# A change to a kernel

A Trainium2 kernel in raw Bass. Each change is traced through the code before it is run; then its result is given, and at the end why.

## The inputs

From the reference program:

~~~python
kernel_name = 'mk_early_fusion_d1_tok_img1024_r4_6d58b0'
~~~

The reference program's inputs, by name, type and shape:

~~~text
x: float32 [64, 3, 96, 96]
txt: float32 [64, 32, 256]
L0_tok_W: float32 [256, 768]
L0_tok_b: float32 [256]
L0_tok_cls_token: float32 [1, 1, 256]
L0_tok_pos_embedding: float32 [1, 37, 256]
L0_attn_Wqkv: float32 [256, 768]
L0_attn_bqkv: float32 [768]
L0_attn_Wout: float32 [256, 256]
L0_attn_bout: float32 [256]
L0_ffn_wg: float32 [256, 8]
L0_ffn_w1: float32 [8, 256, 1024]
L0_ffn_b1: float32 [8, 1024]
L0_ffn_w2: float32 [8, 1024, 256]
L0_ffn_b2: float32 [8, 256]
~~~

## The kernel

This version passes the check below. Parts that the changes do not touch are left out, as marked.

~~~python
from contextlib import ExitStack
import numpy as np
import concourse.bass as bass
from concourse import mybir
F32 = mybir.dt.float32
F16 = mybir.dt.float16
BF16 = mybir.dt.bfloat16
I32 = mybir.dt.int32
U32 = mybir.dt.uint32
ALU = mybir.AluOpType
ACT = mybir.ActivationFunctionType
AX = mybir.AxisListType.X
P = 128
# ... lines 14 to 22 left out
N = B * SEQ
G = 5
NG = -(-N // (P * G))
NT = NG * G
NPAD = NT * P
LAST = N - (NT - 1) * P
E, TOP, HID = 8, 2, 1024
CAP = -(-TOP * N // E)
NS = -(-CAP // P)
CH = 3
ST = NS // CH
NM = HID // P
XW = D + TOP
# ... lines 36 to 40 left out
KEY = NS * E
def after(engine, sem, value):
    if not isinstance(value, int) or value > 0:
        engine.wait_ge(sem, value)
def there(i):
    return not isinstance(i, int) or 0 <= i < NT
def group_there(c):
    return not isinstance(c, int) or 0 <= c < NG
def apart(engine):
    engine.nop(nofuse=True)
class Own:
    def __init__(self, engine, sem):
        self.engine, self.sem, self.base, self.n = engine, sem, 0, 0
    def step(self, base):
        self.base, self.n = base, 0
# ... lines 56 to 58 left out
    def mark(self, instruction):
        instruction.then_inc(self.sem, 1)
        self.n += 1
    def wait(self):
        self.engine.wait_ge(self.sem, self.base + self.n)
def build(nc, x, txt, tok_w, tok_b, cls, pos, wqkv, bqkv, wout, bout, wg, w1, b1, w2, b2, out):
    ctx = ExitStack()
    with ctx:
        def sb(name, shape, dt=F32):
            return ctx.enter_context(nc.sbuf_tensor(name, shape, dt))
        def sem(name):
            return ctx.enter_context(nc.semaphore(name))
# ... lines 71 to 105 left out
        rows = [region_i[:, 0:NS * XW].rearrange("p (j d) -> p j d", d=XW),
                region_q[:, 4 * HW:4 * HW + NS * XW].rearrange("p (j d) -> p j d", d=XW)]
# ... lines 108 to 116 left out
        ones_b = sb("ones_b", [P, P], BF16)
        ones_h = sb("ones_h", [P, P], F16)
        zero_h = sb("zero_h", [P, 2 * TOP * KEY], F16)
        ones_f = sb("ones_f", [P, 1])
        lane = sb("lane", [P, P])
        keys = sb("keys", [P, KEY])
        slot = sb("slot", [P, KEY])
        tile_no = sb("tile_no", [P, NT])
        number = sb("number", [P, 1])
        trash = sb("trash", [P, 1])
# ... lines 127 to 151 left out
        x2 = [x2_even[:, :, :], pat[:, 0:G * D].rearrange("p (t d) -> p t d", d=D)]
        w_cols = sb("w_cols", [P, G, TOP])
        lg = sb("lg", [P, G, E])
        lg2 = sb("lg2", [P, G, E])
        same = sb("same", [P, G, E])
        m12 = sb("m12", [P, G, 2])
        er = sb("er", [P, G, TOP])
        pick = sb("pick", [P, G, TOP * E], BF16)
        cum = sb("cum", [P, G + 1, TOP * E], BF16)
        ex = sb("ex", [P, G, E + 1])
        ssum = sb("ssum", [P, G])
        gp = sb("gp", [P, G, TOP])
        gt = sb("gt", [P, G])
        pm = sb("pm", [P, G, TOP * E])
        posn = sb("posn", [P, G, TOP])
        hi_i = sb("hi_i", [P, G, TOP], I32)
        lo_f = sb("lo_f", [P, G, TOP])
        bad = sb("bad", [P, G, TOP])
        key = sb("key", [P, G, TOP])
        hot_lo = sb("hot_lo", [P, G * TOP, P], BF16)
        hot_key = sb("hot_key", [P, G * TOP, KEY], BF16)
# ... lines 173 to 183 stand in the diff
        to_e = sb("to_e", [P, 2, NS], U32)
        b2_b = sb("b2_b", [P, 2, D])
        ws = sb("ws", [P, 2, NS])
        wtmp = sb("wtmp", [P, 2, NS])
        xt_h, xt_l = (v.rearrange("p s (k n) -> p s k n", k=ND) for v in (pat_h, pat_l))
        hf = x2_even[:, 0:3, :].rearrange("p t d -> p (t d)").rearrange("p (s n) -> p s n", s=2)
        b2w = sb("b2w", [P, 2, D])
        y_sb = sb("y_sb", [P, 3, D])
        bank = [ctx.enter_context(nc.psum_tensor(f"bank{k}", [P, 512], F32)) for k in range(8)]
        (raw_in, raw2_in, consts, qkv_hi, qkv_lo, pos_sum, row0_sum, txt_out, cls_out, pad_out,
         pool_own, dve_own, act_own) = (sem(n) for n in (
             "raw_in", "raw2_in", "consts", "qkv_hi", "qkv_lo", "pos_sum", "row0_sum", "txt_out", "cls_out",
             "pad_out", "pool_own", "dve_own", "act_own"))
        pos_in = [sem(f"pos_in{t}") for t in range(NTX)]
        row0_in = sem("row0_in")
        patch_out = [sem(f"patch_out{t}") for t in range(NTX)]
        x_in = [sem(f"x_in{t}") for t in range(NTX)]
        tk_patch, tk_turned, tk_hi, tk_lo, tk_prod, tk_row, b1_turned, b1_ok = (sem(n) for n in (
            "tk_patch", "tk_turned", "tk_hi", "tk_lo", "tk_prod", "tk_row", "b1_turned", "b1_ok"))
        (h_in, a_var, a_rstd, a_xn, a_turned, a_hi, a_lo, a_q, a_kv, a_qsq, a_v, a_rk, a_kvp, a_nq, a_acc, a_nqc) = (
            sem(n) for n in ("h_in", "a_var", "a_rstd", "a_xn", "a_turned", "a_hi", "a_lo", "a_q", "a_kv", "a_qsq",
                             "a_v", "a_rk", "a_kvp", "a_nq", "a_acc", "a_nqc"))
        kv_hi, kv_ready, rq_ready = (sem(n) for n in ("kv_hi", "kv_ready", "rq_ready"))
        (b_kvb, b_qk, b_qhi, b_qlo, b_prod, b_hb, b_h2, b_var, b_rstd, b_xn, b_turned, b_xt, b_logit, b_lg, b_pick,
         b_rank, b_ex_in, b_ex, b_w, b_hot, b_inv, out_in, rows_out_a) = (sem(n) for n in (
             "b_kvb", "b_qk", "b_qhi", "b_qlo", "b_prod", "b_hb", "b_h2", "b_var", "b_rstd", "b_xn", "b_turned",
             "b_xt", "b_logit", "b_lg", "b_pick", "b_rank", "b_ex_in", "b_ex", "b_w", "b_hot", "b_inv",
             "out_in", "rows_out_a"))
        w_out = sem("w_out")
        b_key = sem("b_key")
# ... lines 214 to 219 stand in the diff
        got = [[sem(f"got{s}_{g}") for g in range(CH)] for s in range(2)]
        (idx_ok, e_turned, e_xhi, e_xlo, e_up, e_gelu, e_hhi, e_hlo, e_down, e_y, added) = (sem(n) for n in (
            "idx_ok", "e_turned", "e_xhi", "e_xlo", "e_up", "e_gelu", "e_hhi", "e_hlo", "e_down", "e_y", "added"))
        def tile(region, i):
            return region[:, i, :] if isinstance(i, int) else region[:, bass.ds(i, 1), :].rearrange("p a d -> p (a d)")
        def gathered(e, s):
            return ((e - s) // 2 + 1) * ST * 16 if isinstance(e, int) else (e - s + 2) * (ST * 8)
        block = ctx.enter_context(nc.Block())
        NF = 2 * (2 + NTX * HP)
        NX = NTX * HP
        @block.sync
        def _(sp):
            def load_x(t):
                for hh in range(2):
                    src = x[:, :, (2 * t + hh) * PATCH:(2 * t + hh + 1) * PATCH, :].rearrange("b c i w -> b c (i w)")
                    dst = x_sb[hh * B:(hh + 1) * B, t].rearrange("p c i w j -> p c (i w j)")
                    sp.dma_start(dst, src).then_inc(x_in[t], 16)
            def load_pos(t):
                for hh in range(2):
                    first = 1 + (2 * t + hh) * HP
                    sp.dma_start(pos_b[hh * B:(hh + 1) * B, t].rearrange("p w d -> p (w d)"),
                                 pos[0, first:first + HP, :].rearrange("w d -> (w d)").partition_broadcast(B)).then_inc(pos_in[t], 16)
            def one(v, e):
                return v[e] if isinstance(e, int) else v[bass.ds(e, 1)].squeeze(0)
# ... lines 244 to 288 left out
            with sp.Fori(0, NG) as c:
# ... lines 290 to 302 left out
            sp.nop().then_inc(w_out, 1)
            rows_of(0, 0)
            with sp.Fori(0, (NG - 1) // 2) as k:
# ... lines 306 to 309 left out
            weights_of(NG - 1)
            def feed(e, s):
# ... lines 312 to 317 left out
                after(sp, e_y, e * NS - NS)
                apart(sp)
                sp.wait_ge(b2_in, e * 16)
                apart(sp)
                sp.dma_start(b2_b[:, s, :], b2_of(e).partition_broadcast(P)).then_inc(b2_in, 16)
            feed(1, 1)
            with sp.Fori(0, (E - 2) // 2) as k:
                feed(k * 2 + 2, 0)
                feed(k * 2 + 3, 1)
        @block.gpsimd
        def _(pool):
            own = Own(pool, pool_own)
            pool.memset(zeros, 0.0).then_inc(consts, 1)
            own(pool.memset(ident[:, :], 0.0))
            own(pool.affine_select(out=ident[:, :], in_=ident[:, :], compare_op=ALU.not_equal, fill=1.0,
                                   base=0, pattern=[[-1, P]], channel_multiplier=1))
            pool.memset(ones_h[:, :], 1.0)
            pool.memset(zero_h[:, :], 0.0)
            pool.memset(ones_f[:, :], 1.0)
            pool.memset(half[:, :], -0.5)
            pool.memset(minus[:, :], -1.0)
            pool.memset(eps[:, :], EPS)
            own(pool.memset(ones_b[:, :], 1.0))
            own(pool.affine_select(out=upper[:, :], in_=ones_b[:, :], compare_op=ALU.is_gt, fill=0.0,
# ... lines 342 to 351 stand in the diff
            pool.memset(cum[:, :, :], 0.0).then_inc(consts, 1)
            for t in range(NTX):
                pool.wait_ge(pos_in[t], 48 if t == 0 else 32)
                pool.tensor_tensor(pos_b[:, t], pos_b[:, t], tokb_b.unsqueeze(1).to_broadcast([P, HP, D]), ALU.add).then_inc(pos_sum, 1)
                if t == 0:
                    pool.wait_ge(row0_in, 32)
                    pool.tensor_tensor(cls_b, cls_b, pos0_b, ALU.add).then_inc(row0_sum, 1)
            ind_2 = ind.rearrange("p i (r b) -> p i r b", r=2)
            pool.memset(ind, 1.0)
            own(pool.memset(ind_t, 1.0))
            own(pool.affine_select(out=ind_2, in_=ind_2, compare_op=ALU.is_ge, fill=0.0, base=-P,
                                   pattern=[[P, NT + 1], [0, 2], [-SEQ, B]], channel_multiplier=1))
            own(pool.affine_select(out=ind_2, in_=ind_2, compare_op=ALU.is_ge, fill=0.0, base=P + SEQ - 1,
                                   pattern=[[-P, NT + 1], [0, 2], [SEQ, B]], channel_multiplier=-1))
            for s in range(2):
                part = ind_t[s * B:(s + 1) * B, :]
                own(pool.affine_select(out=part, in_=part, compare_op=ALU.is_ge, fill=0.0, base=0,
                                       pattern=[[1, NPAD]], channel_multiplier=-SEQ))
                own(pool.affine_select(out=part, in_=part, compare_op=ALU.is_ge, fill=0.0, base=SEQ - 1,
                                       pattern=[[-1, NPAD]], channel_multiplier=SEQ))
            pool.nop().then_inc(consts, 1)
            def group_scale(c):
                pool.wait_ge(a_var, c + 1)
                pool.tensor_tensor(rstd[:, :], veps[:, :], half[:, 0:G], ALU.pow).then_inc(a_rstd, 1)
            def low_kvp(i, s):
                pool.wait_ge(a_kvh, i + 1)
                after(pool, a_acc, i - 1)
                pool.tensor_tensor(kvp_l[:, s, :], kvp[:, s, :], kvp_h[:, s, :], ALU.subtract).then_inc(a_kvl, 1)
            def project(c, half_0):
                for t in range(G):
                    i = c * G + t
                    if there(i - 1):
# ... lines 384 to 386 left out
                    if t == 2 and there(i + G):
# ... lines 388 to 390 left out
                    pool.tensor_tensor(tile(h_all, i), tile(h_all, i), bout_b[:, :], ALU.add).then_inc(b_hb, 1)
            group_scale(0)
            project(0, 0)
            with pool.Fori(0, (NG - 3) // 2) as k:
                project(k * 2 + 1, 1)
                project(k * 2 + 2, 0)
            project(NG - 2, 1)
            project(NG - 1, 0)
# ... lines 399 to 401 left out
            pool.tensor_scalar(rq[:, :], rq[:, :], 1.0 / SCALE, None, ALU.mult).then_inc(rq_ready, 1)
            def low_qk(i, s):
                pool.wait_ge(b_qhi, i + 1)
                after(pool, b_prod, i - 1)
                pool.tensor_tensor(xl[:, s, :], sq[:, s, :], xh[:, s, :], ALU.subtract).then_inc(b_qlo, 1)
            def attend(c, half_0, base):
                own.step(base)
                for t in range(G):
                    i = c * G + t
                    if there(i + 2):
                        low_qk(i + 2, (half_0 + t) % 2)
                    pool.wait_ge(b_var, i + 1)
                    pool.tensor_tensor(nmr[:, t:t + 1], mv[:, t, 0:1], minus[:, :], ALU.mult)
                    own(pool.tensor_tensor(veps[:, t:t + 1], mv[:, t, 1:2], eps[:, :], ALU.add))
                    own(pool.tensor_tensor(rstd[:, t:t + 1], veps[:, t:t + 1], half[:, 0:1], ALU.pow))
                    pool.tensor_tensor(nmr[:, t:t + 1], nmr[:, t:t + 1], rstd[:, t:t + 1], ALU.mult).then_inc(b_rstd, 1)
            PA = 2 * G
            n1 = own.n
            low_qk(0, 0)
            low_qk(1, 1)
            attend(0, 0, n1)
            with pool.Fori(0, (NG - 3) // 2) as k:
                attend(k * 2 + 1, 1, k * 2 * PA + (n1 + PA))
                attend(k * 2 + 2, 0, k * 2 * PA + (n1 + 2 * PA))
            attend(NG - 2, 1, n1 + (NG - 2) * PA)
            attend(NG - 1, 0, n1 + (NG - 1) * PA)
            n1 += NG * PA
            def pull(e, s):
                apart(pool)
                for j in range(NS):
                    m = min(P, CAP - j * P)
# ... lines 433 to 446 stand in the diff
            def expert(e, s, last):
                if not last:
                    after(pool, e_turned, e * NS)
                    after(pool, added, e * NS * 16)
                    pool.tensor_copy(from_e[:, 1 - s, :], from_i[:, bass.ds((e + 1) * NS, NS)])
                    own(pool.tensor_copy(to_e[:, 1 - s, :], to_i[:, bass.ds((e + 1) * NS, NS)]))
                    pull(e + 1, 1 - s)
                for j in range(NS):
                    m = min(P, CAP - j * P)
                    pool.wait_ge(e_y, e * NS + j + 1)
                    after(pool, added, (e * NS + j) * 16)
                    apart(pool)
                    pool.indirect_dma_start(out=out, out_offset=bass.IndirectOffsetOnAxis(ap=to_e[0:m, s, j:j + 1], axis=0),
                                            in_=y_sb[0:m, j % 3, :], in_offset=None, compute_op=ALU.add
                                            ).then_inc(added, 16)
            own.step(n2)
            expert(0, 0, False)
            n3 = n2 + own.n
            with pool.Fori(0, (E - 2) // 2) as k:
                own.step(k * 2 + n3)
                expert(k * 2 + 1, 1, False)
                expert(k * 2 + 2, 0, False)
            expert(E - 1, 1, True)
            pool.wait_ge(added, 16 * NS * E)
        @block.scalar
        def _(act):
# ... lines 473 to 478 left out
            for r in (0, 32):
                act.dma_start(bq_raw[r:r + 1, :], bqkv[0:D].unsqueeze(0)).then_inc(raw2_in, 16)
# ... lines 481 to 487 left out
            def high(f):
                act.wait_ge(tk_turned, f + 1)
                step, part = f // 2, f % 2
                src = bank[f % 4][:, 0:3 * P]
                if step < 2:
                    dst = tokw_h[:, 3 * part:3 * part + 3, step * P:(step + 1) * P]
                    act.activation(dst, src.rearrange("p (k n) -> p k n", k=3), ACT.Copy, scale=SCALE).then_inc(tk_hi, 1)
                else:
                    s = step - 2
# ... lines 497 to 530 left out
            def project(c, half_0):
                for t in range(G):
                    i = c * G + t
                    s = (half_0 + t) % 2
                    if there(i + 1):
                        high_x(i + 1, 1 - s)
                    if there(i - 1):
# ... lines 538 to 551 left out
            with act.Fori(0, (NG - 3) // 2) as k:
                project(k * 2 + 1, 1)
                project(k * 2 + 2, 0)
            project(NG - 2, 1)
            project(NG - 1, 0)
# ... lines 557 to 563 left out
            def times_token(c, ts):
                for t in ts:
# ... lines 566 to 568 left out
                    two = slice(t * TOP, (t + 1) * TOP)
                    act.activation(hot_token[:, two, 0, :], hot_key[:, two, :], ACT.Copy,
                                   scale=tile_no[:, i:i + 1] if isinstance(i, int) else tile_no[:, bass.ds(i, 1)])
                    act.activation(hot_token[:, two, 1, :], hot_key[:, two, :], ACT.Copy,
                                   scale=number[:, :]).then_inc(b_key, 1)
            def attend(c, half_0, pairs):
                for t in range(G):
# ... lines 576 to 579 left out
                    if there(i + 2):
# ... lines 581 to 585 left out
                    if there(i - 1):
# ... lines 587 to 593 left out
                    if there(i - 2):
# ... lines 595 to 604 left out
            with act.Fori(1, (NG - 1) // 2) as k:
                attend(k * 2, 0, k)
                attend(k * 2 + 1, 1, k)
            for c in range(NG - 1, NG + 2):
                attend(c, c % 2, c // 2)
            def expert(e, s, last):
                for g in range(CH):
                    w = min(ST * P, CAP - g * ST * P)
                    u = e * CH + g
                    v = (s + g) % 2
                    for j in range(ST):
# ... lines 616 to 625 left out
                        if j == 1 and g == 2 and not last:
                            after(act, e_down, e * NS)
                            split_w2(e + 1, 1 - s)
                    for m in range(NM):
# ... lines 630 to 633 left out
                        bcol = b1_cols[:, m:m + 1] if isinstance(e, int) and e == 0 else b1_cols[:, bass.ds(e * NM + m, 1)]
# ... lines 635 to 642 left out
        def _(dve):
            own = Own(dve, dve_own)
            own(dve.memset(bq_raw, 0.0))
            dve.nop().then_inc(qkv_lo, 1)
            def low(f):
                act_done = f + 1
                dve.wait_ge(tk_hi, act_done)
                step, part = f // 2, f % 2
                src = bank[f % 4][:, 0:3 * P]
                if step < 2:
                    o = tokw_l[:, 3 * part:3 * part + 3, step * P:(step + 1) * P]
                    i1 = tokw_h[:, 3 * part:3 * part + 3, step * P:(step + 1) * P]
                    dve.scalar_tensor_tensor(o, src.rearrange("p (k n) -> p k n", k=3), SCALE, i1,
                                             ALU.mult, ALU.subtract).then_inc(tk_lo, 1)
                else:
                    s = step - 2
                    after(dve, tk_prod, s - 1)
                    cut = slice(part * 3 * P, (part + 1) * 3 * P)
                    dve.tensor_tensor(pat_l[:, s % 2, cut], src, pat_h[:, s % 2, cut], ALU.subtract).then_inc(tk_lo, 1)
            def row(s):
# ... lines 663 to 668 left out
                dve.scalar_tensor_tensor(store[:, t % 2, w, :], bank[4 + s % 2][:, 0:D], 1.0 / SCALE, pos_b[:, t, w, :],
                                         ALU.mult, ALU.add).then_inc(tk_row, 1)
            for f in range(8):
                low(f)
            for s in range(NX):
                if s == NX - 6:
                    dve.wait_ge(qkv_hi, 1)
                    dve.scalar_tensor_tensor(qkv_l[:, :, :], qkv_raw, SCALE, qkv_h[:, :, :], ALU.mult, ALU.subtract)
                if s == NX - 5:
                    dve.scalar_tensor_tensor(wo_l[:, :, :], wo_raw, SCALE, wo_h[:, :, :], ALU.mult, ALU.subtract)
                    dve.scalar_tensor_tensor(bq_hl[32:33, :], bq_raw[32:33, :], SCALE, bq_hl[32:33, :],
                                             ALU.mult, ALU.subtract).then_inc(qkv_lo, 1)
# ... lines 681 to 684 left out
            def split_w1(e, s):
                dve.wait_ge(w1_hi, e + 1)
                dve.scalar_tensor_tensor(w1l[s], w1_raw, SCALE, w1h[s], ALU.mult, ALU.subtract).then_inc(w1_lo, 1)
            def split_w2(e, s):
                dve.wait_ge(w2_hi, e + 1)
                dve.scalar_tensor_tensor(w2l[s], w2_raw, SCALE, w2h[s], ALU.mult, ALU.subtract).then_inc(w2_lo, 1)
# ... lines 691 to 699 left out
            def variance(last):
                own(last)
                apart(dve)
                for t in range(G):
                    last = dve.bn_aggr(mv[:, t, :], stats[:, t, :])
                own(last)
                dve.tensor_scalar(veps[:, :], mv[:, :, 1], EPS, None, ALU.add).then_inc(a_var, 1)
            def normal(i, t, s):
                after(dve, a_turned, i - 1)
                dve.tensor_scalar(xn[:, s, :], tile(h_all, i), mv[:, t, 0:1], rstd[:, t:t + 1],
                                  ALU.subtract, ALU.mult).then_inc(a_xn, 1)
            def low_x(i, s):
                dve.wait_ge(a_hi, i + 1)
                after(dve, a_q, i - 1)
                dve.tensor_tensor(xl[:, s, :], bank[s][:, 0:D], xh[:, s, :], ALU.subtract).then_inc(a_lo, 1)
            def project(c, half_0, base):
                own.step(base)
                for t in range(G):
                    i = c * G + t
                    s = (half_0 + t) % 2
                    if there(i + 1):
                        low_x(i + 1, 1 - s)
                    if there(i + 2):
# ... lines 723 to 733 stand in the diff
                            variance(last)
            def product(i, t, s):
                dve.wait_ge(a_rk, i + 1)
                after(dve, a_kvl, i - 1)
                dve.scalar_tensor_tensor(kvp[:, s, :], kvb[s][:, 0:D], rk[:, t:t + 1], kvb[s][:, D:2 * D],
                                         ALU.mult, ALU.mult).then_inc(a_kvp, 1)
            variance(statistics(0, range(G)))
            dve.wait_ge(a_rstd, 1)
            normal(0, 0, 0)
            normal(1, 1, 1)
            low_x(0, 0)
            n0 = own.n
            PP = 2
            project(0, 0, n0)
            with dve.Fori(0, (NG - 3) // 2) as k:
                project(k * 2 + 1, 1, k * 2 * PP + (n0 + PP))
                project(k * 2 + 2, 0, k * 2 * PP + (n0 + 2 * PP))
            project(NG - 2, 1, n0 + (NG - 2) * PP)
            project(NG - 1, 0, n0 + (NG - 1) * PP)
            product(NT - 1, G - 1, (NT - 1) % 2)
            dve.wait_ge(a_nq, NT)
            dve.tensor_copy(nq[:, :], bank[7][:, 0:NT]).then_inc(a_nqc, 1)
            n1 = n0 + (NG - 1) * PP
            dve.wait_ge(kv_hi, 1)
            dve.scalar_tensor_tensor(kv_hl[B:2 * B, :], bank[6][B:2 * B, 0:D], 1.0 / SCALE, kv_hl[B:2 * B, :],
                                     ALU.mult, ALU.subtract).then_inc(kv_ready, 1)
            dve.wait_ge(rq_ready, 1)
            def multiply_qk(i, s):
                dve.wait_ge(b_kvb, i + 1)
                after(dve, b_qlo, i - 1)
                dve.tensor_tensor(sq[:, s, :], bank[s][:, 0:D], tile(q_all, i), ALU.mult).then_inc(b_qk, 1)
            def attend(c, half_0, base):
                own.step(base)
                for t in range(G):
                    i = c * G + t
                    s = (half_0 + t) % 2
                    if there(i):
                        dve.wait_ge(b_prod, i + 1)
                        own.mark(dve.scalar_tensor_tensor(tile(h_all, i), bank[2 + s][:, 0:D],
                                                     rq[:, i:i + 1] if isinstance(i, int) else rq[:, bass.ds(i, 1)],
                                                     tile(h_all, i), ALU.mult, ALU.add))
                    if there(i + 2):
                        multiply_qk(i + 2, s)
                    if there(i):
# ... lines 778 to 793 left out
            def one_hots(n, c):
# ... lines 795 to 797 left out
                if n == 0:
                    dve.wait_ge(b_inv, c * G + 1)
                two = slice(t * TOP, (t + 1) * TOP)
                if n % 2 == 0:
                    dve.tensor_tensor(hot_lo[:, two, :], lane[:, :].unsqueeze(1).to_broadcast([P, TOP, P]),
                                      lo_f[:, t, :].unsqueeze(2).to_broadcast([P, TOP, P]), ALU.is_equal)
                else:
                    dve.tensor_tensor(hot_key[:, two, :], keys[:, :].unsqueeze(1).to_broadcast([P, TOP, KEY]),
                                      key[:, t, :].unsqueeze(2).to_broadcast([P, TOP, KEY]), ALU.is_equal).then_inc(b_hot, 1)
# ... lines 807 to 810 left out
            def is_last(c):
                return isinstance(c, int) and c == NG - 1
            def first_choice(c):
                dve.wait_ge(b_lg, c + 1)
                own_and(dve.tensor_reduce(m12[:, :, 0:1], lg[:, :, :], AX, ALU.max), 5, c - 1)
                own_and(dve.tensor_tensor(same[:, :, :], lg[:, :, :], m12[:, :, 0:1].to_broadcast([P, G, E]), ALU.is_equal), 6, c - 1)
                own_and(dve.tensor_tensor(same[:, :, :], same[:, :, :], rev[:, :].unsqueeze(1).to_broadcast([P, G, E]), ALU.mult), 7, c - 1)
                own_and(dve.tensor_reduce(er[:, :, 0:1], same[:, :, :], AX, ALU.max), 8, c - 1)
                own_and(dve.tensor_tensor(pick[:, :, 0:E], same[:, :, :], er[:, :, 0:1].to_broadcast([P, G, E]), ALU.is_equal), 9, c - 1)
            def second_choice(c):
                own(dve.scalar_tensor_tensor(lg2[:, :, :], pick[:, :, 0:E], -BIG, lg[:, :, :], ALU.mult, ALU.add))
                own(dve.tensor_reduce(m12[:, :, 1:2], lg2[:, :, :], AX, ALU.max))
                own(dve.tensor_tensor(same[:, :, :], lg2[:, :, :], m12[:, :, 1:2].to_broadcast([P, G, E]), ALU.is_equal))
                own(dve.tensor_tensor(same[:, :, :], same[:, :, :], rev[:, :].unsqueeze(1).to_broadcast([P, G, E]), ALU.mult))
                own(dve.tensor_reduce(er[:, :, 1:2], same[:, :, :], AX, ALU.max))
                own(dve.tensor_tensor(pick[:, :, E:2 * E], same[:, :, :], er[:, :, 1:2].to_broadcast([P, G, E]), ALU.is_equal))
            def count_choices(c):
                if is_last(c):
                    own(dve.memset(pick[LAST:P, G - 1, :], 0.0))
                own.mark(dve.tensor_copy(cum[:, 0, :], cum[:, G, :]))
                dve.tensor_tensor(ex[:, :, 0:E], lg[:, :, :], m12[:, :, 0:1].to_broadcast([P, G, E]), ALU.subtract)
                own.wait()
                for t in range(G):
                    add = dve.tensor_tensor(cum[:, t + 1, :], cum[:, t, :], pick[:, t, :], ALU.add)
                    if t == 0:
                        own.mark(add)
                        dve.tensor_tensor(ex[:, :, E:E + 1], m12[:, :, 1:2], m12[:, :, 0:1], ALU.subtract).then_inc(b_ex_in, 1)
                        own.wait()
                    elif t + 1 < G:
                        own(add)
                add.then_inc(b_pick, 1)
            def places(c):
                dve.wait_ge(b_rank, c + 1)
# ... lines 844 to 849 stand in the diff
                dve.scalar_tensor_tensor(lo_f[:, :, :], hi_i[:, :, :], -float(P), posn[:, :, :], ALU.mult, ALU.add)
                own(dve.scalar_tensor_tensor(key[:, :, :], er[:, :, :], -float(NS), hi_i[:, :, :], ALU.mult, ALU.add))
                own(dve.scalar_tensor_tensor(bad[:, :, :], posn[:, :, :], -0.5, bad[:, :, :], ALU.is_lt, ALU.add))
                own(dve.scalar_tensor_tensor(key[:, :, :], bad[:, :, :], NOWHERE, key[:, :, :], ALU.mult, ALU.add))
                if is_last(c):
                    own(dve.memset(key[LAST:P, G - 1, :], NOWHERE))
            def gate_weights(c):
                dve.wait_ge(b_ex, c + 1)
                own_and(dve.tensor_reduce(ssum[:, :], ex[:, :, 0:E], AX, ALU.add), 0, c)
                own_and(dve.reciprocal(gp[:, :, 0], ssum[:, :]), 1, c)
                own_and(dve.tensor_tensor(gp[:, :, 1], gp[:, :, 0], ex[:, :, E], ALU.mult), 2, c)
                own_and(dve.tensor_tensor(gt[:, :], gp[:, :, 0], gp[:, :, 1], ALU.add), 3, c)
                own_and(dve.tensor_scalar(gt[:, :], gt[:, :], GATE_EPS, None, ALU.max), 4, c)
                own(dve.reciprocal(gt[:, :], gt[:, :]))
                dve.wait_ge(w_out, c * 16 + 1)
                dve.tensor_tensor(w_cols[:, :, :], gp[:, :, :], gt[:, :].unsqueeze(2).to_broadcast([P, G, TOP]), ALU.mult).then_inc(b_w, 1)
            dve.wait_ge(b_hb, NT)
            multiply_qk(0, 0)
            multiply_qk(1, 1)
            n2 = n1 + own.n
            attend(0, 0, n2)
            n2 += own.n
            attend(1, 1, n2)
            n2 += own.n
            AG = G + 29
            with dve.Fori(1, (NG - 1) // 2) as k:
                attend(k * 2, 0, (k - 1) * 2 * AG + n2)
                assert own.n == AG, own.n
                attend(k * 2 + 1, 1, (k - 1) * 2 * AG + (n2 + AG))
            n3 = n2 + (NG - 3) * AG
            for c in range(NG - 1, NG + 2):
                attend(c, c % 2, n3)
                n3 += own.n
# ... lines 883 to 911 stand in the diff
                u, v = e * CH + g, (s + g) % 2
                for j in js:
                    m = min(P, CAP - (g * ST + j) * P)
                    dve.wait_ge(e_xhi, u * ST + j + 1)
                    if j == 0:
                        after(dve, e_up, (u - 1) * NM)
                    dve.tensor_tensor(xt_l[:, v, :, j * P:j * P + m],
                                      bank[(s + g * ST + j) % 2][:, 0:D].rearrange("p (k n) -> p k n", k=ND)[:, :, 0:m],
                                      xt_h[:, v, :, j * P:j * P + m], ALU.subtract).then_inc(e_xlo, 1)
            def expert(e, s, last, base):
                own.step(base)
                for g in range(CH):
                    w = min(ST * P, CAP - g * ST * P)
                    u = e * CH + g
                    v = (s + g) % 2
                    nxt = (e, s, g + 1) if g + 1 < CH else None if last else (e + 1, 1 - s, 0)
                    for m in range(NM):
                        k = u * NM + m
                        dve.wait_ge(e_gelu, k + 1)
                        if m == 0:
                            after(dve, e_down, (u - 1) * ST)
                        dve.tensor_copy(hid_h[v][:, m, 0:w], hf[:, m % 2, 0:w]).then_inc(e_hhi, 1)
                        dve.wait_ge(e_hhi, k + 1)
                        dve.tensor_tensor(hid_l[v][:, m, 0:w], hf[:, m % 2, 0:w], hid_h[v][:, m, 0:w],
                                          ALU.subtract).then_inc(e_hlo, 1)
                    if nxt:
                        split_rows(*nxt, (0, 1))
                    if g == 0:
                        def cols(tab):
                            return tab[:, e * NS:(e + 1) * NS] if isinstance(e, int) else tab[:, bass.ds(e * NS, NS)]
                        for gg in range(CH):
                            dve.wait_ge(got[s][gg], gathered(e, s))
                        own(dve.tensor_tensor(ws[:, s, :], rows[s][:, :, D], cols(t0), ALU.mult))
                        own(dve.tensor_tensor(wtmp[:, s, :], rows[s][:, :, D + 1], cols(t1), ALU.mult))
                        own(dve.tensor_tensor(ws[:, s, :], ws[:, s, :], wtmp[:, s, :], ALU.add))
                        own(dve.tensor_scalar(wtmp[:, s, :], ws[:, s, :], 1.0 / SCALE, None, ALU.mult))
                        dve.wait_ge(b2_in, e * 16 + 16)
                    for j in range(ST):
# ... lines 950 to 952 left out
                        own(dve.tensor_scalar(b2w[0:m, jj % 2, :], b2_b[0:m, s, :], ws[0:m, s, jj:jj + 1], None, ALU.mult))
                        dve.wait_ge(e_down, k + 1)
                        after(dve, added, (k - 2) * 16)
                        dve.scalar_tensor_tensor(y_sb[0:m, jj % 3, :], bank[5 + (s + jj) % 2][0:m, 0:D],
                                                 wtmp[0:m, s, jj:jj + 1], b2w[0:m, jj % 2, :],
                                                 ALU.mult, ALU.add).then_inc(e_y, 1)
# ... lines 959 to 964 left out
            EO = 4 + NS
# ... lines 966 to 973 left out
        def _(pe):
# ... lines 975 to 982 left out
            def turn(f):
                step, part = f // 2, f % 2
                if f >= 4:
                    pe.wait_ge(tk_lo, f - 3)
                for k in range(3):
                    kt = 3 * part + k
                    if step < 2:
                        src = tokw_raw[:, step, kt * P:(kt + 1) * P]
                    else:
                        s = step - 2
# ... lines 993 to 1026 left out
            def sum_q(i, s):
                pe.wait_ge(a_qsq, i + 1)
                dst = bank[7][:, i:i + 1] if isinstance(i, int) else bank[7][:, bass.ds(i, 1)]
# ... lines 1030 to 1032 left out
            def sum_kv(i, s):
                pe.wait_ge(a_kvl, i + 1)
                lhs = ind[:, i + 1, :] if isinstance(i, int) else ind[:, bass.ds(i + 1, 1), :].rearrange("p a b -> p (a b)")
                first, final = isinstance(i, int) and i == 0, isinstance(i, int) and i == NT - 1
                pe.matmul(bank[6][:, 0:D], lhs, kvp_h[:, s, :], start=first, stop=False)
                pe.matmul(bank[6][:, 0:D], lhs, kvp_l[:, s, :], start=False, stop=final).then_inc(a_acc, 1)
            def project(c, half_0):
                for t in range(G):
# ... lines 1041 to 1059 left out
                    if there(i + 2):
                        turn_x(i + 2, s)
                    if there(i - 1):
                        sum_q(i - 1, 1 - s)
                    if there(i - 2):
                        sum_kv(i - 2, s)
            turn_x(0, 0)
            turn_x(1, 1)
            project(0, 0)
            with pe.Fori(0, (NG - 3) // 2) as k:
                project(k * 2 + 1, 1)
                project(k * 2 + 2, 0)
            project(NG - 2, 1)
            project(NG - 1, 0)
            sum_q(NT - 1, (NT - 1) % 2)
            sum_kv(NT - 2, NT % 2)
            sum_kv(NT - 1, (NT - 1) % 2)
            pe.wait_ge(a_nqc, 1)
            pe.wait_ge(kv_ready, 1)
            def spread(i, s):
                after(pe, b_qk, i - 1)
                rhs = ind_t[:, i * P:(i + 1) * P] if isinstance(i, int) else ind_t[:, bass.ds(i * P, P)]
                for k in range(ND):
                    last = pe.matmul(bank[s][:, k * P:(k + 1) * P], kv_hl[:, k * P:(k + 1) * P], rhs,
                                     start=True, stop=True)
                last.then_inc(b_kvb, 1)
            def ranks(c):
                pe.wait_ge(b_pick, c + 1)
                dst = bank[5][:, 0:G * TOP * E]
# ... lines 1089 to 1094 stand in the diff
                    for n in range(t * TOP, (t + 1) * TOP):
                        k = n % TOP
                        last = pe.matmul(bank[7][:, 2 * k * KEY:2 * (k + 1) * KEY], hot_lo[:, n, :],
                                         hot_token[:, n, :, :].rearrange("p a k -> p (a k)"),
                                         start=False, stop=False, skip_group_check=True)
                    if isinstance(c, int) and c == NG - 1 and t == G - 1:
                        last = add_zeros(bank[7][:, 0:2 * TOP * KEY], 2 * TOP * KEY, False)
                    last.then_inc(b_inv, 1)
            def attend(c, half_0):
                for t in range(G):
                    i = c * G + t
                    s = (half_0 + t) % 2
                    if there(i + 2):
                        spread(i + 2, s)
                    if there(i):
                        pe.wait_ge(b_qlo, i + 1)
                        after(pe, b_h2, i - 1)
                        for k in range(ND):
                            cut = slice(k * P, (k + 1) * P)
                            last = three(bank[2 + s][:, 0:D], xh[:, s, cut], xl[:, s, cut], wo_h[:, k, :], wo_l[:, k, :],
                                         k == 0, k == ND - 1)
                        last.then_inc(b_prod, 1)
                    if t == 1 and group_there(c - 2):
                        ranks(c - 2)
                    if there(i - 2):
# ... lines 1120 to 1122 left out
                        for k in range(ND):
                            last = pe.transpose(bank[4][:, k * P:(k + 1) * P], src[:, (t - 2) % G, k * P:(k + 1) * P], ident[:, :])
                        last.then_inc(b_turned, 1)
                    if there(i - 3):
                        u = (t - 3) % G
                        pe.wait_ge(b_xt, i - 2)
                        if u == 0:
                            after(pe, b_lg, c)
                        for k in range(ND):
                            last = pe.matmul(bank[6][:, u * E:(u + 1) * E], xn[:, 1 - s, k * P:(k + 1) * P],
                                             wg_sb[:, k, :], start=k == 0, stop=k == ND - 1)
                        last.then_inc(b_logit, 1)
                    if t >= 3 and group_there(c - 2):
                        invert(c - 2, (0, 1) if t == 3 else (2, 3, 4))
            add_zeros(bank[7][:, 0:2 * TOP * KEY], 2 * TOP * KEY, True).then_inc(b_inv, 1)
            spread(0, 0)
            spread(1, 1)
            attend(0, 0)
            attend(1, 1)
            with pe.Fori(1, (NG - 1) // 2) as k:
                attend(k * 2, 0)
# ... lines 1144 to 1151 stand in the diff
                    m = min(P, CAP - (g * ST + j) * P)
                    k = (e * CH + g) * ST + j
                    if j == 0:
                        pe.wait_ge(got[s][g], gathered(e, s))
                    after(pe, e_xlo, k - 1)
                    for kk in range(ND):
                        last = pe.transpose(bank[(s + g * ST + j) % 2][:, kk * P:kk * P + m],
                                            rows[s][0:m, g * ST + j, kk * P:(kk + 1) * P], ident[0:m, 0:m])
                    last.then_inc(e_turned, 1)
            def expert(e, s, last_one):
                for g in range(CH):
                    w = min(ST * P, CAP - g * ST * P)
                    u = e * CH + g
                    v = (s + g) % 2
                    if g == 0:
                        pe.wait_ge(w1_lo, e + 1)
                    pe.wait_ge(e_xlo, u * ST + ST)
                    for m in range(NM):
                        after(pe, e_gelu, u * NM + m - 3)
                        for k in range(ND):
                            cut = slice(m * P, (m + 1) * P)
# ... lines 1173 to 1215 left out
~~~

## The check

Each version is built for the chip and then run in the instruction-level simulator with its race detector on. The run must end, and the outputs must be finite and agree with the reference within bounds. A version can fail by a data race, a semaphore race, a deadlock, NaN or inf, wrong values, a read of memory that it has not written, or a refusal by the build. The simulator fills memory that was never written with NaN and refuses most reads of bytes that still belong to an earlier tile.

## Change 1, to the kernel above

~~~diff
--- before.py
+++ after.py
@@ -173,11 +173,14 @@
         hot_token = sb("hot_token", [P, G * TOP, 2, KEY], BF16)
         bkv_b = hot_lo[:, :, :].rearrange("p n c -> p (n c)").bitcast(F32)[:, 0:2 * D]
         kvb = [vs_flat, hot_token[:, :, :, :].rearrange("p n a k -> p (n a k)").bitcast(F32)[:, 0:2 * D]]
-        cnt = sb("cnt", [P, TOP * E])
-        t0 = sb("t0", [P, KEY])
-        t1 = sb("t1", [P, KEY])
+        t01 = sb("t01", [P, TOP, KEY])
+        t0, t1 = t01[:, 0, :], t01[:, 1, :]
+        in_cap = sb("in_cap", [P, KEY])
+        slot_r = sb("slot_r", [P, KEY])
+        spill = sb("spill", [P, KEY])
         ids = sb("ids", [P, KEY])
         tmp = sb("tmp", [P, KEY])
+        tok2 = sb("tok2", [P, TOP, KEY])
         from_i = sb("from_i", [P, KEY], U32)
         to_i = sb("to_i", [P, KEY], U32)
         from_e = sb("from_e", [P, 2, NS], U32)
@@ -214,6 +217,7 @@
         rows_out = [rows_out_a, sem("rows_out_b")]
         pad2_out = sem("pad2_out")
         a_kvb, a_kvh, a_kvl = sem("a_kvb"), sem("a_kvh"), sem("a_kvl")
+        counts_ok, masks_ok = sem("counts_ok"), sem("masks_ok")
         counted, tables = sem("counted"), sem("tables")
         w1_in, w2_in, w1_hi, w1_lo, w2_hi, w2_lo, b2_in = (sem(n) for n in (
             "w1_in", "w2_in", "w1_hi", "w1_lo", "w2_hi", "w2_lo", "b2_in"))
@@ -342,10 +346,12 @@
                                    base=0, pattern=[[1, P]], channel_multiplier=-1))
             pool.iota(lane[:, :], [[1, P]], base=0, channel_multiplier=0, allow_small_or_imprecise_dtypes=True)
             pool.iota(keys[:, :], [[1, KEY]], base=-KEY, channel_multiplier=0, allow_small_or_imprecise_dtypes=True)
-            pool.iota(slot[:, :].rearrange("p (e j) -> p e j", e=E), [[0, E], [P, NS]], base=0, channel_multiplier=1,
-                      allow_small_or_imprecise_dtypes=True)
+            own(pool.iota(slot[:, :].rearrange("p (e j) -> p e j", e=E), [[0, E], [P, NS]], base=0, channel_multiplier=1,
+                          allow_small_or_imprecise_dtypes=True))
             pool.iota(tile_no[:, :], [[1, NT]], base=0, channel_multiplier=0, allow_small_or_imprecise_dtypes=True)
             pool.iota(number[:, :], [[1, 1]], base=0, channel_multiplier=1, allow_small_or_imprecise_dtypes=True)
+            own(pool.tensor_scalar(in_cap[:, :], slot[:, :], CAP - 0.5, None, ALU.is_lt))
+            own(pool.tensor_scalar(slot_r[:, :], slot[:, :], -1.0, CAP - 1.0, ALU.mult, ALU.add))
             pool.iota(trash[:, :], [[1, 1]], base=N, channel_multiplier=1, allow_small_or_imprecise_dtypes=True)
             pool.iota(rev[:, :], [[-1, E]], base=E, channel_multiplier=0,
                       allow_small_or_imprecise_dtypes=True)
@@ -433,14 +439,24 @@
                     pool.indirect_dma_start(out=rows[s][0:m, j, :], out_offset=None, in_=x_rows,
                                             in_offset=bass.IndirectOffsetOnAxis(ap=from_e[0:m, s, j:j + 1], axis=0)
                                             ).then_inc(got[s][j // ST], 16)
+            pool.wait_ge(counts_ok, 1)
+            own.step(n1)
+            for k in range(TOP):
+                own(pool.tensor_tensor(t01[:, k, :], t01[:, k, :], in_cap[:, :], ALU.mult))
+            own(pool.tensor_tensor(tmp[:, :], t0, t1, ALU.mult))
+            own(pool.tensor_tensor(t1, t1, tmp[:, :], ALU.subtract))
+            own(pool.tensor_tensor(tmp[:, :], t0, t1, ALU.add))
+            own(pool.tensor_tensor(tmp[:, :], tmp[:, :], trash[:, :].to_broadcast([P, KEY]), ALU.mult))
+            own(pool.tensor_tensor(spill[:, :], trash[:, :].to_broadcast([P, KEY]), tmp[:, :], ALU.subtract))
+            pool.nop().then_inc(masks_ok, 1)
             pool.wait_ge(tables, 1)
-            pool.tensor_copy(from_e[:, 0, :], from_i[:, 0:NS])
-            own.step(n1)
-            own(pool.tensor_copy(to_e[:, 0, :], to_i[:, 0:NS]))
+            own(pool.tensor_copy(from_e[:, 0, :], from_i[:, 0:NS]))
             pool.wait_ge(rows_out[0], 16 * (NG - NG // 2))
             pool.wait_ge(rows_out[1], 16 * (NG // 2))
             pool.wait_ge(w_out, 16 * NG + 1)
             pull(0, 0)
+            pool.wait_ge(tables, 2)
+            own(pool.tensor_copy(to_e[:, 0, :], to_i[:, 0:NS]))
             pool.wait_ge(out_in, 16 * NG)
             pool.wait_ge(pad2_out, 16)
             n2 = n1 + own.n
@@ -723,11 +739,11 @@
                         if t == 3:
                             dve.wait_ge(a_rstd, c + 2)
                         normal(i + 2, (t + 2) % G, s)
+                    if there(i - 1):
+                        product(i - 1, (t - 1) % G, 1 - s)
                     dve.wait_ge(a_kv, i + 1)
                     after(dve, a_kvp, i - 1)
                     dve.tensor_tensor(kvb[s], bank[4 + s][:, 0:2 * D], bkv_b, ALU.add).then_inc(a_kvb, 1)
-                    if there(i - 1):
-                        product(i - 1, (t - 1) % G, 1 - s)
                     if t < 3 and there(i + G):
                         last = statistics(c + 1, ((0, 1), (2, 3), (4,))[t])
                         if t == 2:
@@ -844,6 +860,14 @@
                 own(dve.tensor_tensor(pm[:, :, :], bank[5][:, 0:G * TOP * E].rearrange("p (t k) -> p t k", t=G),
                                       pick[:, :, :], ALU.mult))
                 own(dve.tensor_reduce(posn[:, :, :], pm[:, :, :].rearrange("p t (k e) -> p t k e", k=TOP), AX, ALU.add))
+                if is_last(c):
+                    dve.wait_ge(counted, 1)
+                    for k, number_of in ((0, slot), (1, slot_r)):
+                        of = bank[5][:, (G * TOP + k) * E:(G * TOP + k + 1) * E]
+                        last = dve.tensor_tensor(t01[:, k, :].rearrange("p (e j) -> p e j", e=E),
+                                                 number_of[:, :].rearrange("p (e j) -> p e j", e=E),
+                                                 of.unsqueeze(2).to_broadcast([P, E, NS]), ALU.is_lt)
+                    last.then_inc(counts_ok, 1)
                 own(dve.tensor_scalar(posn[:, :, 1:2], posn[:, :, 1:2], -1.0, CAP - 1.0, ALU.mult, ALU.add))
                 dve.tensor_scalar(hi_i[:, :, :], posn[:, :, :], -(P - 1) / 2, 1.0 / P, ALU.add, ALU.mult)
                 own(dve.tensor_scalar(bad[:, :, :], posn[:, :, :], CAP - 0.5, None, ALU.is_gt))
@@ -883,29 +907,16 @@
             own.step(n3)
             for n in range(5, 2 * G):
                 one_hots(n, NG - 1)
-            dve.wait_ge(counted, 1)
-            own(dve.tensor_copy(cnt[:, :], bank[6][:, 0:TOP * E]))
-            def count(k):
-                return cnt[:, k * E:(k + 1) * E].unsqueeze(2).to_broadcast([P, E, NS])
-            def ej(v):
-                return v[:, :].rearrange("p (e j) -> p e j", e=E)
-            own(dve.tensor_tensor(ej(t0), ej(slot), count(0), ALU.is_lt))
-            own(dve.scalar_tensor_tensor(t0[:, :], slot[:, :], CAP - 0.5, t0[:, :], ALU.is_lt, ALU.mult))
-            own(dve.tensor_scalar(tmp[:, :], slot[:, :], -1.0, CAP - 1.0, ALU.mult, ALU.add))
-            own(dve.tensor_tensor(ej(t1), ej(tmp), count(1), ALU.is_lt))
-            own(dve.scalar_tensor_tensor(t1[:, :], tmp[:, :], -0.5, t1[:, :], ALU.is_gt, ALU.mult))
-            own(dve.tensor_tensor(tmp[:, :], t0[:, :], t1[:, :], ALU.mult))
-            own(dve.tensor_tensor(t1[:, :], t1[:, :], tmp[:, :], ALU.subtract))
-            for k, v in enumerate((ids, tmp)):
-                own(dve.tensor_scalar(v[:, :], bank[7][:, 2 * k * KEY:(2 * k + 1) * KEY], float(P), None, ALU.mult))
-                own(dve.tensor_tensor(v[:, :], bank[7][:, (2 * k + 1) * KEY:(2 * k + 2) * KEY], v[:, :], ALU.add))
-            own(dve.tensor_tensor(ids[:, :], ids[:, :], t0[:, :], ALU.mult))
-            own(dve.tensor_tensor(tmp[:, :], tmp[:, :], t1[:, :], ALU.mult))
-            own(dve.tensor_tensor(ids[:, :], ids[:, :], tmp[:, :], ALU.add))
-            own(dve.tensor_copy(from_i[:, :], ids[:, :]))
-            own(dve.tensor_tensor(tmp[:, :], t0[:, :], t1[:, :], ALU.add))
-            own(dve.tensor_scalar(tmp[:, :], tmp[:, :], -1.0, 1.0, ALU.mult, ALU.add))
-            own(dve.scalar_tensor_tensor(ids[:, :], tmp[:, :], trash[:, 0:1], ids[:, :], ALU.mult, ALU.add))
+            dve.wait_ge(b_inv, NG * G + 1)
+            own(dve.tensor_scalar(tok2[:, :, :], bank[7][:, 0:2 * TOP * KEY].rearrange("p (c a k) -> p c a k", c=TOP, a=2)[:, :, 0, :],
+                                  float(P), None, ALU.mult))
+            own(dve.tensor_tensor(tok2[:, :, :], bank[7][:, 0:2 * TOP * KEY].rearrange("p (c a k) -> p c a k", c=TOP, a=2)[:, :, 1, :],
+                                  tok2[:, :, :], ALU.add))
+            dve.wait_ge(masks_ok, 1)
+            own(dve.tensor_tensor(tok2[:, :, :], tok2[:, :, :], t01[:, :, :], ALU.mult))
+            own(dve.tensor_tensor(ids[:, :], tok2[:, 0, :], tok2[:, 1, :], ALU.add))
+            dve.tensor_copy(from_i[:, :], ids[:, :]).then_inc(tables, 1)
+            own(dve.tensor_tensor(ids[:, :], ids[:, :], spill[:, :], ALU.add))
             dve.tensor_copy(to_i[:, :], ids[:, :]).then_inc(tables, 1)
             n4 = own.base + own.n
             def split_rows(e, s, g, js):
@@ -1089,6 +1100,9 @@
                 pe.matmul(dst, upper[:, :], pick[:, :, :].rearrange("p t k -> p (t k)"), start=True, stop=False)
                 pe.matmul(dst, ones_b[:, :], cum[:, 0:G, :].rearrange("p t k -> p (t k)"),
                           start=False, stop=True).then_inc(b_rank, 1)
+                if isinstance(c, int) and c == NG - 1:
+                    pe.matmul(bank[5][:, G * TOP * E:(G + 1) * TOP * E], ones_b[:, :], cum[:, G, :],
+                              start=True, stop=True).then_inc(counted, 1)
             def invert(c, ts):
                 for t in ts:
                     pe.wait_ge(b_key, c * G + t + 1)
@@ -1144,8 +1158,7 @@
                 attend(k * 2 + 1, 1)
             for c in range(NG - 1, NG + 2):
                 attend(c, c % 2)
-            pe.matmul(bank[6][:, 0:TOP * E], ones_b[:, :], cum[:, G, :], start=True, stop=True).then_inc(counted, 1)
-            pe.wait_ge(tables, 1)
+            pe.wait_ge(tables, 2)
             up = [2, 3, 4, 7]
             def turn_rows(e, s, g, js):
                 for j in js:
~~~

### Trace

1. The hunks, in order:
   - SBUF: `cnt` goes. `t0`/`t1` become halves of `t01`. `in_cap`, `slot_r`, `spill` and `tok2` are new.
   - Semaphores `counts_ok` and `masks_ok` are new.
   - GpSimd prologue: `slot` iota is waited on; `in_cap` and `slot_r` are built.
   - GpSimd after `attend`: masks made in `t01`, `tmp`, `spill`; `from_e` after `tables` 1, `to_e` after `tables` 2.
   - VectorE `project`: `product(i - 1)` moves ahead of the `kvb[s]` add.
   - VectorE `places`: in the last group, waits `counted` and compares bank 5 columns 80 to 95 with `slot` and `slot_r`.
   - VectorE tail: mask arithmetic removed, `tok2` used, `tables` incremented twice.
   - TensorE `ranks`: in the last group, a count matmul into bank 5.
   - TensorE tail: the bank 6 count matmul goes; the wait becomes `tables` 2.

2. Names and space. `t01` is first written by the VectorE comparisons, both halves. `in_cap`, `slot_r` and `spill` are written by GpSimd before any read. `tok2` is written by the `tensor_scalar` before it is read. Growth is five KEY-wide fp32 rows less 64 bytes per partition; the total cannot be formed, as allocations are left out. `cols(t0)` slices an access pattern of the same [P, KEY] shape, so the expert reads still name the right columns.

3. Prologue. `own(pool.iota(slot...))` waits before `in_cap` reads `slot`; `slot_r` follows with its own wait. The final `pool.nop().then_inc(consts, 1)` comes after all of these waits, and the two tables are later read through semaphores that follow it. The added marks raise `own.n`, and `n1 = own.n` carries that into the attend bases.

4. Mask arithmetic. Before: t0 = (slot < count0) and (slot < CAP - 0.5). Now `t01[:, 0]` is multiplied by `in_cap`, the same product. Before: t1 used tmp = CAP - 1 - slot, and slot > -0.5 in that form equals slot < CAP - 0.5. Now `slot_r` is that tmp and the factor is again `in_cap`. Then t1 loses t0*t1, and `spill` = trash - trash*(t0 + t1), which equals trash*(1 - t0 - t1). Values are unchanged.

5. GpSimd counts. `n1 += NG * PA` with PA = 10 matches two marks for each of five tiles. `own.step(n1)` then takes 2 + 5 + 1 + 1 = 9 marks before `n2 = n1 + own.n`. Every mask step is waited on, so `pool.nop().then_inc(masks_ok, 1)` follows completed work even though a nop is no completion signal by itself.

6. VectorE tail. Is bank 7 complete at `dve.wait_ge(b_inv, NG * G + 1)`? `add_zeros(..., True)` gives 1, and `last.then_inc(b_inv, 1)` stands inside `for t in ts`, so five per group: 1 + 5*NG. The bound equals the total. Each tail operation has at most one PSUM input, which the VectorE rules allow. `from_i` is copied from `ids` before the add rewrites `ids`, a write after read on one engine with no wait between; the Trainium skill's VectorE page warns about read after write and is silent on this case. `spill` is covered by `masks_ok`.

7. `tables`. Value 1 means `from_i`, value 2 means `to_i`. GpSimd's `to_e` copy waits for 2; TensorE waits for 2 before bank 7 becomes an `up` bank. Both increments come from VectorE in order. Any other waiter in the left-out SP and ACT lines is not visible.

8. `product` move. At tile i VectorE now waits `a_rk` i before adding `kvb[s]` for tile i. `kvb[1 - s]` for tile i - 1 was added in the preceding trip. At i = 0 there is no product; at i = 1 it needs `a_rk` 1 and `after(dve, a_kvl, -1)` is void; a middle trip i = 12 needs `a_rk` 12 and `a_kvl` 10; at NT - 1 it needs `a_rk` NT - 1 and `a_kvl` NT - 3, and the trailing `product(NT - 1, ...)` remains. Could ScalarE need `a_kvb` i + 1 before `a_rk` i? Its lines are left out, so nothing here establishes a cycle.

9. Deadlock round the counts. `counted` is incremented in `ranks(NG - 1)` after only `b_pick` NG, which comes before `places`. `counts_ok` follows without GpSimd. GpSimd then gives `masks_ok`, which VectorE awaits much later. No cycle shows here.

10. The count matmul's operands. `cum[:, G, :]` is final after `b_pick` NG. The output columns are 80 to 95, inside 512, disjoint from the ranks' 0 to 79. `start=True` clears bits over the bank, but the rank group is closed, so its data stay. `places` reads the counts behind `dve.wait_ge(counted, 1)`.

11. Which accesses to bank 5 overlap? TensorE issues the second rank matmul with `.then_inc(b_rank, 1)`, and directly after it the matmul into `bank[5][:, G * TOP * E:(G + 1) * TOP * E]`, with no wait between. VectorE passes `dve.wait_ge(b_rank, c + 1)` at that increment and starts `own(dve.tensor_tensor(pm..., bank[5][:, 0:G * TOP * E]...))`. Its wait on `counted` stands two operations later. So a TensorE write and a VectorE read touch one bank on all four quadrants.

12. Does another line order them? For c = NG - 1, `ranks` runs in `attend(NG + 1)` at t = 1. There `there(i)` and `there(i - 2)` are false, since i is at least NT + 5, so no `b_prod` or `b_turned` arises after the count matmul. The next TensorE signal is `b_inv` from `invert(NG - 1)`, which needs `key` from this same `places`. An unseen wait of VectorE thus has no later TensorE event to rely on, apart from `counted` itself, whose printed wait comes after the read.

13. Disjoint columns do not help: by the Trainium skill's PSUM account, a TensorE write and a VectorE access to one bank and quadrant at once collide whatever the address. Before the change the counts went to bank 6, after all groups' logits had been consumed. No line closes this one.

14. Weighing. Mask values, semaphore totals and operands hold. The unordered pair on bank 5 is present on every schedule, in the last group, and precedes any later trouble. The forecast is a PSUM bank conflict reported as a data race. The doubt is whether the detector compares banks or only bytes, since the byte ranges are disjoint; the unseen ScalarE order in `project` is a smaller risk.

Verdict before the run: it fails with a data race (chance of passing: 36 in 100).

### Result

The version failed with a data race.

~~~text
PsumBankConflict: PSUM bank conflict (core 0): DVE READ(bank5) and the earlier PE WRITE(bank5) both use PSUM bank 5, partitions 0-31, and nothing orders them: the earlier instruction is PE instruction #1851 and engine DVE is only synchronized with PE instructions through #1850.
Prior Instruction I-8414 :  PE Matmult out=[dt.float32@bank5_set+80:[[512, 128], [1, 16]]] in=[dt.bfloat16@cum_set+80:[[96, 128], [1, 16]], dt.bfloat16@ones_b_set:[[128, 128], [1, 128]]] start_tensor_calc=True stop_tensor_calc=True tile_size=(128, 128) tile_position=(0, 0)  update:S[counted]++1
Current Instruction I-5070 : DVE TensorTensor wait:S[b_rank]>=7 out=[dt.float32@pm_set:[[80, 128], [1, 80]]] in=[dt.float32@bank5_set:[[512, 128], [1, 80]], dt.bfloat16@pick_set:[[80, 128], [1, 80]]] op=AluOpType.mult  update:S[dve_own]++1
~~~

## Trying a fix

Step 11 found this. Matmult I-8414, PE #1851, updates `counted`; TensorTensor I-5070 waits only for `b_rank` >= 7, so VectorE is synchronized through #1850. The wait for `counted` must stand before the `pm` read, the first access of bank 5 in the last group.

~~~diff
--- before.py
+++ after.py
@@ -858,9 +858,10 @@
             def places(c):
                 dve.wait_ge(b_rank, c + 1)
+                if is_last(c):
+                    dve.wait_ge(counted, 1)
                 own(dve.tensor_tensor(pm[:, :, :], bank[5][:, 0:G * TOP * E].rearrange("p (t k) -> p t k", t=G),
                                       pick[:, :, :], ALU.mult))
                 own(dve.tensor_reduce(posn[:, :, :], pm[:, :, :].rearrange("p t (k e) -> p t k e", k=TOP), AX, ALU.add))
                 if is_last(c):
-                    dve.wait_ge(counted, 1)
                     for k, number_of in ((0, slot), (1, slot_r)):
                         of = bank[5][:, (G * TOP + k) * E:(G * TOP + k + 1) * E]
~~~

VectorE now waits for the count matmul before it reads either column range of bank 5, and the comparisons come later on the same engine. TensorE issues that matmul right after the ranks without waiting for `places`, so no deadlock arises, and no `own` count changes. The run had reached `b_rank` 7, which speaks for the moved `product`. What remains is a hidden fault in the mask handover or the tail. Chance of passing: 88 in 100.

The patched version passed the check.

The run confirms that the bank 5 pair is ordered and that no second fault shows in the simulator; the patched version was not run on a chip. The patch cures the fault. The last group's `b_rank` increment could instead stand on the count matmul, in place of its `counted` increment, with the wait for `counted` dropped. "the first access of bank 5" means VectorE's first there; TensorE writes the ranks before it.

## Why change 1 failed

The deciding rule comes from the message and from the Trainium skill's PSUM page: engines must be kept apart by bank and quadrant, not by address. Before the change the counts went to `bank[6]`, and no TensorE write to bank 5 followed the last group's `b_rank` increment before VectorE's read.

A run on a chip could go wrong: the skill page reports `PSUM_COLLISION` and mostly wrong data for a colliding read, disjoint columns included. Whether the two overlap in time in this kernel was not measured on a chip.

The trace in hindsight. The forecast was right, and steps 11 to 13 decided it.

Step 4 words one comparison loosely, "slot > -0.5 in that form": the code compares `tmp[:, :]`, which holds CAP - 1 - slot, with -0.5. Its equivalence with `slot` below CAP - 0.5 still holds.

The doubt in step 14, "whether the detector compares banks or only bytes", is settled: banks. Steps 7 and 8 rested on left-out SP and ACT lines; the patched version's pass removes those doubts for the simulator. Step 3 holds on printed lines: VectorE passes `dve.wait_ge(a_rstd, 1)` long before it reads `slot_r`, and GpSimd gives that increment in `group_scale(0)`, after its prologue.

To carry over. When a matmul is added to a PSUM bank behind a matmul that already signals a reader, check that every access by another engine to the same bank and quadrant is ordered with the added matmul, even where the columns are disjoint. That access can wait for an increment on the added matmul or on a later one, or the added matmul can wait until that access is done.
